# A change to a kernel

A Trainium2 kernel in raw Bass. Each change is traced through the code before it is run; then its result is given, and at the end why.

## The kernel

This version passes the check below. Parts that the changes do not touch are left out, as marked.

~~~python
import concourse.bass as bass
import numpy as np
from concourse import mybir
from contextlib import ExitStack
F32, F16, BF16, U32, I32 = (mybir.dt.float32, mybir.dt.float16, mybir.dt.bfloat16, mybir.dt.uint32,
                            mybir.dt.int32)
ALU = mybir.AluOpType
ACT = mybir.ActivationFunctionType
AX = mybir.AxisListType
class Count:
    def __init__(self, sem):
        self.sem, self.n = sem, 0
# ... lines 13 to 15 left out
def build(nc, A, out):
    P = 128
    B, S, D = A["x"].shape
    KEYS = A["ctx_1024"].shape[1]
    TOKENS = B * S
    TILES = TOKENS // P
    E, _, F = A["L0_ffn_W1"].shape
    K = 2
    FC = F // P
    GT = 4
    GROUPS = TILES // GT
# ... lines 27 to 29 left out
    REGION = TOKENS + P
    SLOT_TILES = K * TOKENS // P + E - 1
    SPARE = E - 1
    TRASH = (E + SPARE) * P
    PACK = 8
    PACKS = -(-SLOT_TILES // PACK)
    AHEAD = GROUPS // 2
    WHOLE = -(-(AHEAD * GT * K * P - E * (P - 1)) // P) // PACK * PACK
# ... lines 38 to 48 left out
    with ctx:
        def sb(name, shape, dt=F32):
            return ctx.enter_context(nc.sbuf_tensor(name, shape, dt))
        def signal(name):
            return ctx.enter_context(nc.semaphore(name))
        bank = [ctx.enter_context(nc.psum_tensor(f"bank{i}", [P, 512], F32)) for i in range(8)]
        slots = nc.dram_tensor("slot_rows", (E * REGION + SPARE * P, ROW), F16).ap()
        slot_words = slots.bitcast(U32)
# ... lines 57 to 73 left out
        zero_rows = sb("zero_rows", [P, E + SPARE, ROW], F16)
# ... lines 75 to 103 left out
        sdT = [sb(f"sdT{n}", [c, P]) for n, c in enumerate((FIRST, TILES - FIRST))]
# ... lines 105 to 119 left out
        w2_rows = sb("w2_rows", [2, E * D])
        c2 = sb("c2", [P, E * D])
        w1_last = [t[:, n * F:(n + 1) * F] for t in (w2_mean, c2) for n in range(E * D // F)] + [
            t[:, 0:E * P].bitcast(F32) for t in w2l]
        g2 = sb("g2", [P, E * D])
        be2_diag = sb("be2_diag", [2 * GT * E, GT * D])
        ss = sb("ss", [P, 2 * FC + 1])
        gmax = sb("gmax", [P, 1])
        bound = sb("bound", [P, 2])
        top_exp = sb("top_exp", [P, 2])
        half_exp = sb("half_exp", [P, 2], U32)
        sc_exp = sb("sc_exp", [P, 2], U32)
        sc = sb("sc", [P, 2])
        squared = sb("squared", [P, 2])
        epsS = sb("epsS", [P, 2])
        st1a = sb("st1a", [P, TILES, 6])
        apart, apart2, within = (sb(name, [P, TILES]) for name in ("apart", "apart2", "within"))
        st = sb("st", [P, GT, 6])
        mv = sb("mv", [P, GT, 2])
        ve1, y1, yy1, vyy1, z1, rstd1, nrstd1, dev1 = (sb(name, [P, TILES]) for name in (
            "ve1", "y1", "yy1", "vyy1", "z1", "rstd1", "nrstd1", "dev1"))
        ve2, y2, yy2, vyy2, z2, rstd2, nmr2 = (sb(name, [P, GT]) for name in (
            "ve2", "y2", "yy2", "vyy2", "z2", "rstd2", "nmr2"))
        guess0 = sb("guess0", [P, 1])
        xT = [sb(f"xT{n}", [P, GT * P]) for n in range(2)]
        smax = sb("smax", [P, GT])
        nmax = sb("nmax", [P, GT])
        ex = sb("ex", [P, GT, KEYS])
        prob = sb("prob", [P, GT, KEYS])
        psum_ = sb("psum_", [P, GT])
        rsum = sb("rsum", [P, GT])
        pT = sb("pT", [P, 2, P])
        xt = sb("xt", [P, GT, D])
        lg0 = sb("lg0", [P, GT, E])
        lg = sb("lg", [P, GT, E])
        top = sb("top", [P, TILES, 8])
        topi = sb("topi", [P, GT, 8], U32)
        oh = sb("oh", [P, GROUPS, K, GT, E])
        mask = [sb(f"mask{n}", [P, GT * E], BF16) for n in range(2)]
        pick = sb("pick", [P, K, GT * E])
        pos = sb("pos", [P, 2, K, GT], U32)
        pay = [sb(f"pay{n}", [P, K, GT, ROW], F16) for n in range(2)]
        gd = sb("gd", [P, TILES])
        ge_ = sb("ge_", [P, TILES])
        gs = sb("gs", [P, TILES])
        gate = sb("gate", [P, K, TILES])
        shares = sb("shares", [P, K, GROUPS, GT, E])
        partsT = zero_rows[:, :, :].rearrange("p n r -> p (n r)")[0:2 * GT * E, 0:GROUPS * P].bitcast(F32)
        cnti = sb("cnti", [P, (LEVELS - 1) * E], I32)
        nti = sb("nti", [P, (LEVELS - 1) * E], I32)
        level = sb("level", [P, (LEVELS + 1) * E])
        of_two = sb("of_two", [P, (LEVELS + 1) * E - 1])
        of_four = sb("of_four", [P, (LEVELS + 1) * E - 3])
        whole = level[:, E:2 * E]
        ntri = sb("ntri", [P, E, E])
        ends_at = sb("ends_at", [P, RUNS])
        steps = sb("steps", [P, 2, RUNS])
        ended = sb("ended", [P, RUNS])
        added = sb("added", [P, 2, RUNS])
        place = sb("place", [P, 2, 2])
        row_tab = sb("row_tab", [1, SLOT_TILES], U32)
        packed = sb("packed", [1, PACKS], U32)
        tail = sb("tail", [1, E], U32)
        NX = 11
# ... lines 184 to 189 stand in the diff
        vo_all = vo[:, :, :].rearrange("p c d -> p (c d)")
        squares = vo_all[:, 0:2 * P + 1]
        s2, vv = ([sb(f"{name}_{n}", [P, 1]) for n in range(4)] for name in ("s2", "vv"))
        sd, rs = ([sb(f"{name}_{n}", [P, 2]) for n in range(4)] for name in ("sd", "rs"))
        u, ur = ([cxT[:, n * D:(n + 1) * D] for n in range(at, at + 3)] for at in (0, 3))
        rg = [sb(f"rg_{n}", [P, 1]) for n in range(4)]
        st2 = [sb(f"st2_{n}", [P, 6]) for n in range(4)]
        mv2 = [sb(f"mv2_{n}", [P, 2]) for n in range(4)]
        w_ = [cx[:, n, :] for n in range(3)]
        z = [vo_all[:, n * D:(n + 1) * D] for n in range(3, 3 + NZ)] + [cx[:, n, :] for n in range(3, 3 + NW - NZ)]
        w2_flat = w2f[:, :, :].rearrange("p c d -> p (c d)")
        HG = GROUPS // 2
        ya = [t[:, n * GT * D:(n + 1) * GT * D].rearrange("p (i d) -> p i d", i=GT)
              for t in (w1f, w2_flat) for n in range(GROUPS)]
        ya = [ya[K * g:K * g + K] for g in range(GROUPS)]
        H = E // 2
        WK, WQ, WV, WO = (w4[:, q, :] for q in range(4))
        psX, psH, psY = bank[0:2], bank[2:5], bank[5:8]
        N_TAB = PACKS * PACK
        REGION_TILES = REGION // P
        def flat(name):
            return A[name].rearrange("e f -> (e f)")
        def row1(name):
            return A[name].rearrange("(o n) -> o n", o=1)
        def repeat(row, n):
            return row.rearrange("p (a d) -> p a d", a=1).to_broadcast([1, n, row.shape[1]])
        def cols(t, e_):
            return t[:, e_ * F:(e_ + 1) * F]
        def by_expert(t):
            return t[:, :].rearrange("p (e f) -> p e f", f=WS)[:, :, 0:P]
        def unit(t, n):
            return by_expert(t[n % FC])[:, n // FC * H:(n // FC + 1) * H, :]
        def unit_in(t, n):
            return t.rearrange("p (e c f) -> p e c f", e=E, c=FC)[:, n // FC * H:(n // FC + 1) * H, n % FC, :]
        def of_chunk(t, c):
            return t.rearrange("p (e c f) -> p e c f", e=E, c=FC)[:, :, c, :]
        LAG1, LAG2 = 2, 4
        def sd1(j):
            return sd[(j + LAG1) % 4][:, 0:1]
        def rs1(j):
            return rs[(j + LAG1) % 4][:, 0:1]
        def sd2(j):
            return sd[(j + LAG2) % 4][:, 1:2]
        def rs2(j):
            return rs[(j + LAG2) % 4][:, 1:2]
        def rooted(p):
            return p - LAG1 + 1
        def hi_all(j):
            return hl[j % 3][:, :, 0, :]
        def lo_all(j):
            return hl[j % 3][:, :, 1, :]
        SHARE_AT = 16
        offsets_at = {SHARE_AT + 4 + 2 * g: g for g in range(2)}
        def offset_bank(g):
            if g < 2:
                return psX[g]
            return psH[(SLOT_TILES - 5 + g) % 3] if g < 5 else psY[(SLOT_TILES - 8 + g) % 3]
        def group_done(g):
            return (max(g + 1, AHEAD) * GT * K * P + E * (P - 1)) // P
        def place_bank(n):
            return bank[0] if n == 0 else bank[4]
        def half(t, h):
            return t[:, h * H * D:(h + 1) * H * D]
        def attn(b, q):
            return bank[3 + b][:, q * (D + E):(q + 1) * (D + E)]
        def group(t, g):
            return t[:, g * GT:(g + 1) * GT, :]
        def by_place(i):
            return i % 2 * 2 + i // 2
        def per_key(t):
            return t.rearrange("p (i a) -> p i a", a=1).to_broadcast([P, GT, KEYS])
        base = bank[5][:, 64:64 + GT * E]
        rows_by = bank[5][:, 128:128 + (LEVELS - 1) * E]
        def pairs(t):
            return t.rearrange("p (b q) d -> p b q d", q=2)
        def as_row(ap, n):
            return ap.rearrange("p (a e) -> p a e", a=1).to_broadcast([ap.shape[0], n, ap.shape[1]])
        ld_wkq, ld_wv, ld_wo, ld_bq, ld_bvo, ld_br, ld_b1, ld_gb, ld_b2, ld_g2, ld_be2 = (
# ... lines 268 to 274 stand in the diff
            "ones_ready", "ident_ready", "zeros_ready", "constants"))
        PE_SETUP = ("wr_mean", "wkq", "ctxT0", "key_col", "wo", "keys0", "key_bias0", "ctxT1", "sdT0", "wvo",
                    "values0", "key_bias1", "keys1", "gains", "sdT1", "values1", "values2")
        ACT_SETUP = ("ctxT0", "key_col", "wo", "keys0", "key_bias0", "sdT0", "ctxT1", "wvo", "vb", "values0",
                     "key_bias1", "keys1", "sdT1", "values1", "values2")
        p_setup, c_setup, c_exp, c_wrc, c_wkq, s_var1, s_guess1, s_sd, s_sel = (signal(n) for n in (
            "pe_setup", "act_setup", "exp_loaded", "wr_centred", "wkq_centred", "var1_eps", "rstd1_guess", "sd1",
            "bias_rows"))
        def from_pe(eng, step):
            eng.wait_ge(p_setup, PE_SETUP.index(step) + 1)
        def from_act(eng, step):
            eng.wait_ge(c_setup, ACT_SETUP.index(step) + 1)
        def ends(sem, order, step, done, ins):
            assert order[len(done)] == step
            done.append(step)
            ins.then_inc(sem, 1)
        q_wkq = signal("chain_wkq")
        p_xT, s_xT, p_score, s_smax, s_prob, s_norm, p_pT, s_pT, p_attn, s_var, s_x2, s_guess2, s_xt, s_hi, s_lo, \
            s_mask, p_rank, s_pos, p_base = (signal(n) for n in (
                "pe_xT", "xT", "pe_score", "nmax", "exp", "normed", "pe_pT", "pT", "pe_attn", "var2", "x2",
                "rstd2_guess", "xt", "pay_hi", "pay_lo", "mask", "pe_rank", "pos", "pe_base"))
        s_copy = [signal(f"pay_copy{n}") for n in range(2)]
        s_sc = [signal(f"scatter{n}") for n in range(2)]
        q_stat, q_root1, q_root2, q_max, q_sum, q_top, q_pos, q_scale, q_tab, q_gate = (signal(n) for n in (
            "chain_stat", "chain_root1", "chain_root2", "chain_max", "chain_sum", "chain_top", "chain_pos",
            "chain_scale", "chain_tables", "chain_gate"))
        s_diff, s_gexp, s_gated, s_gate = (signal(n) for n in ("gate_diff", "gate_exp", "gates_in_rows", "gates"))
        s_diag, s_share, p_share, s_shareT, p_off = (signal(n) for n in (
            "be2_diag", "shares", "pe_shares", "sharesT", "pe_offsets"))
        s_gm, s_ss, s_ss3, p_tot, s_tot, s_scale, s_w1x = (signal(n) for n in (
            "gains", "square_sums", "gain_square", "pe_totals", "totals", "scale", "w1_less_last"))
        p_rows, s_rows_, st_sums, ld_off, s_c2, p_low, s_low = (signal(n) for n in (
            "pe_w2_rows", "w2_rows", "w2_sums", "ld_offset", "c2", "pe_low", "low_copied"))
        ld_mean = [signal(f"ld_mean{h}") for h in range(2)]
        s_w2c, s_w2h, s_w2l, s_w1h, s_w1l = (signal(n) for n in (
            "w2_centred", "w2_hi", "w2_lo", "w1_hi", "w1_lo"))
        s_tail, s_zero = signal("tails"), signal("zeroed")
        s_place, p_place, s_tab = (signal(n) for n in ("places", "pe_places", "tables"))
        p_h, s_rh, s_rl, p_y, s_hsum, s_s2, s_vv, s_std1, s_u, s_ur, s_st2, s_ag2, s_std2, s_w, \
            s_rs, s_z = (signal(n) for n in (
                "pe_h", "r_hi", "r_lo", "pe_y", "sum", "square_diag", "var1", "std1",
                "affine", "relu2", "stats2", "aggr2", "std2", "gained", "rstd", "z"))
        s_row = [signal(f"rows{n}") for n in range(NX)]
        s_ans = [signal(f"answer{n}") for n in range(NZ)]
        s_rg = signal("gate_over_sd")
        s_word = [signal(f"words{n}") for n in range(NS)]
        s_backs = [signal(f"back{n}") for n in range(3)]
        s_back_last = signal("back_last_second")
        s_back = [s_backs[max(g - GROUPS + 3, 0)] for g in range(GROUPS)]
        q_res, s_res, s_out = (signal(n) for n in ("chain_result", "result", "stored"))
        def scattered(n):
# ... lines 326 to 331 stand in the diff
                  6: {10: (12,), 11: (13,), 12: (14,), 13: (15,), 21: (16, 17, 18, 19)},
                  7: {1: (20,), 2: (21,), 3: (22,), 4: (23,), 5: (24,), 6: (25,), 7: (26,), 8: (27,), 10: (28,), 11: (29,),
                      12: (30,), 13: (31,)}}
        UP_LO = {7: {14: (3,)}, 8: {4: (4,), 6: (5,), 8: (6,), 10: (7,)}}
        DOWN_SQUARES = {1: (0, 1), 2: (2, 3)}
        UP_SQUARES_MID, UP_SQUARES = {4: (1,)}, {3: (0,), 4: (2, 3)}
        UP_HI = {5: (0, 1, 2), 6: (3, 4, 5, 6)}
        DOWN_HI = {7: (1, 2, 3)}
        UP_BY_PE, DOWN_BY_PE = 3, 4
        FIRST_BY_PE = (2, 3, 4)
        block = ctx.enter_context(nc.Block())
        def pack_regs(eng, first, last):
            regs = [eng.alloc_register(f"pack{q}") for q in range(first, last)]
            eng.load(regs, packed[0:1, first:last])
            return [eng.snap(r, min_val=0, max_val=P * ((1 << (BITS * PACK)) - 1)) for r in regs]
        def column(eng, reg, j):
            return eng.snap((reg >> (BITS * (j % PACK))) & ((E - 1) * P), min_val=0, max_val=(E - 1) * P)
        @block.sync
        def sync(eng):
            for h in range(2):
                tiles = slice(h * CTX_TILES // 2, (h + 1) * CTX_TILES // 2)
                eng.dma_start(cx[:, tiles, :], ctx_in[:, tiles, :]).then_inc(ld_ctx[h], 16)
            eng.dma_start(bcol[:, 0:1], A["L0_xattn_bq"].rearrange("(p o) -> p o", o=1)).then_inc(ld_bq, 16)
            def tokens(g):
                eng.dma_start(x[:, g * GT:(g + 1) * GT, :].rearrange("p (b q) d -> p b (q d)", q=2),
                              x_in[:, 2 * g:2 * g + 2, :]).then_inc(ld_x[g], 16)
            for g in range(GROUPS):
                tokens(g)
            eng.dma_start(gb[0:NB, :], flat("L0_ffn_g1").rearrange("(c p) -> c p", p=P)).then_inc(ld_gb, 16)
            eng.dma_start(gb[NB:2 * NB, :], flat("L0_ffn_be1").rearrange("(c p) -> c p", p=P)).then_inc(ld_gb, 16)
            for h in range(2):
                eng.dma_start(w1f[:, h * H * F:(h + 1) * H * F].rearrange("p (e f) -> p e f", e=H),
                              A["L0_ffn_W1"][h * H:(h + 1) * H].rearrange("e d f -> d e f")).then_inc(ld_w1[h], 16)
            for h in range(2):
                eng.dma_start(w2f[:, h * H * FC:(h + 1) * H * FC, :],
                              A["L0_ffn_W2"][h * H:(h + 1) * H].rearrange("e (c p) d -> p (e c) d", p=P)
                              ).then_inc(ld_w2[h], 16)
            for e_ in range(E):
                eng.dma_start(w1_last[e_], A["L0_ffn_W1"][e_, D - 1:D, :].to_broadcast([P, F])
                              ).then_inc(ld_w1[e_ // H], 16)
            eng.dma_start(b2row[:, :], flat("L0_ffn_b2").rearrange("(o n) -> o n", o=1)).then_inc(ld_b2, 16)
            eng.wait_ge(s_diag, 1)
            for n in range(2):
                for i in range(GT):
                    row = (n * GT + i) * E
                    eng.dma_start(be2_diag[row:row + E, i * D:(i + 1) * D], A["L0_ffn_be2"]).then_inc(ld_be2, 16)
            def rows_of(regs, table, first, least, most):
                n = min(len(regs), table.shape[1] - first)
# ... lines 380 to 395 stand in the diff
                    eng.wait_ge(s_tab, 1)
                    for n in range(2):
                        eng.wait_ge(s_sc[n], scattered(AHEAD - 2 + n))
                    for j in range(NX):
                        tile_rows(j)
                eng.wait_ge(s_lo, g + 1)
                eng.dma_start(pay[g % 2][:, 1, :, 0:2 * D], pay[g % 2][:, 0, :, 0:2 * D]).then_inc(s_copy[g % 2], 16)
                if g in (3, 4):
                    h = g - 3
                    eng.wait_ge(s_rows_, h + 1)
                    eng.dma_start(half(w2_sums, h), half(w2_rows, h)).then_inc(st_sums, 16)
                    eng.wait_ge(st_sums, 16 * (h + 1))
                    eng.dma_start(half(w2_mean, h), half(w2_sums[0:1, :], h).to_broadcast([P, H * D])
                                  ).then_inc(ld_mean[h], 16)
                    eng.dma_start(half(c2, h), half(w2_sums[1:2, :], h).to_broadcast([P, H * D])).then_inc(ld_off, 16)
                if g > 0:
                    continue
                for h in range(2):
                    eng.wait_ge(ld_w1[h], 16 * (1 + H))
                eng.dma_start(w1f[D - 1:D, :], flat("L0_ffn_b1").rearrange("(o n) -> o n", o=1)).then_inc(ld_b1, 16)
                eng.wait_ge(s_const, 1)
                eng.dma_start(slots[E * REGION:, :].rearrange("(n p) r -> p n r", p=P), zero_rows[:, E:, :]
                              ).then_inc(s_zero, 16)
                eng.dma_start(g2[:, :], flat("L0_ffn_g2").rearrange("(o n) -> o n", o=1).to_broadcast([P, E * D])
                              ).then_inc(ld_g2, 16)
            def answers_back(g):
                done = min(group_done(g), SLOT_TILES)
                for j in range(done - NZ, done):
                    eng.wait_ge(s_ans[j % NZ], answered(j))
                for k in range(K):
                    eng.dma_start(ya[g][k].rearrange("p (b q) d -> p b (q d)", q=2), ans_v[k, g]).then_inc(
                        s_back_last if g == GROUPS - 1 and k else s_back[g], 16)
            back_at = {}
            for g in range(GROUPS - 2):
                back_at[min(max(max(back_at, default=0) + 2, group_done(g) + NX + 8), SLOT_TILES - 1)] = g
            for j in range(NX, SLOT_TILES):
                if j == NX:
                    eng.wait_ge(s_tail, 1)
                    tails = rows_of(regs[0:E] if NX // E % 2 else regs[E:], tail[:, :], 0, 0, (E - 1) * REGION + TOKENS)
                    for e_ in range(E):
                        eng.dma_start(slots[bass.ds(tails[e_], P), :], zero_rows[:, e_, :]).then_inc(s_zero, 16)
                if j == WHOLE:
                    eng.wait_ge(s_zero, 16 * (E + 1))
                    for n in range(2):
# ... lines 440 to 447 stand in the diff
                eng.wait_ge(s_res, GROUPS + b)
                eng.dma_start(out_v[:, 2 * GROUPS - 2 + b:2 * GROUPS - 1 + b, :, :],
                              pairs(ya[GROUPS - 1][1])[:, b:b + 1, :, :]).then_inc(s_out, 16)
            eng.wait_ge(s_out, 16 * (GROUPS + 1))
        @block.gpsimd
        def gpsimd(eng):
            eng.memset(ones[:, :], 1.0).then_inc(s_ones, 1)
            eng.wait_ge(s_ones, 1)
            eng.affine_select(out=ident[:, :], in_=ones[:, :], compare_op=ALU.is_equal, fill=0.0, base=0,
                              pattern=[[-1, P]], channel_multiplier=1).then_inc(s_ident, 1)
            eng.memset(ones16[:, :], 1.0)
            eng.memset(onesb[:, :], 1.0)
            eng.memset(guess0[:, :], 0.5 * LN2 * (BIAS - 0.043)).then_inc(s_ones, 1)
            for n in range(2):
                eng.memset(second[:, n:n + 1], float(n))
            eng.memset(be2_diag[:, :], 0.0).then_inc(s_diag, 1)
            eng.memset(zero_rows[:, :, :], 0.0).then_inc(s_zeros, 1)
            for n in range(2):
                eng.memset(pay[n][:, 0, :, D - 1:D], 1.0)
                eng.memset(pay[n][:, 0, :, 2 * D - 1:2 * D], 0.0)
            for n in range(4):
                eng.memset(sd[n][:, :], 1.0)
            for c in range(FC):
                eng.memset(w2h[c][:, :].rearrange("p (e f) -> p e f", f=WS)[:, :, P:], 1.0)
            eng.iota(iota_e[:, :, :], [[0, GT], [1, E]], base=0, channel_multiplier=0,
                     allow_small_or_imprecise_dtypes=True)
            eng.iota(home_row[:, :, :, :], [[TOKENS, K], [S, B], [1, 2]], base=TRASH, channel_multiplier=2)
            eng.iota(slot_at[:, :], [[P, N_TAB]], base=0, channel_multiplier=0, allow_small_or_imprecise_dtypes=True)
            eng.iota(slot_col[:, :], [[WHOLE, 2]], base=0, channel_multiplier=1, allow_small_or_imprecise_dtypes=True)
            eng.memset(level[:, 0:E], 0.0)
            for n in range(LEVELS):
                last = n == LEVELS - 1
                eng.memset(region_step[:, n * E:(n + 1) * E - 1], float(REGION_TILES))
                eng.memset(region_step[:, (n + 1) * E - 1:(n + 1) * E], float(-REGION_TILES * (E - 1)))
                eng.memset(steps[:, 1, n * E:(n + 1) * E - 1], 1.0)
                eng.memset(steps[:, 1, (n + 1) * E - 1:(n + 1) * E], 0.0 if last else float(1 - E))
            for n in range(2):
                eng.memset(top_exp[:, n:n + 1], float(BIAS + SC_TOP[n]))
            for k in range(PACK):
                eng.memset(digits[:, :, k:k + 1], float(P << (BITS * k)))
            eng.iota(region0[:, :], [[REGION, E]], base=0, channel_multiplier=0, allow_small_or_imprecise_dtypes=True)
            eng.memset(twos[:, :], 2.0).then_inc(s_ones, 1)
            eng.wait_ge(s_ones, 3)
            eng.affine_select(out=ident16[:, :], in_=ones16[:, :], compare_op=ALU.is_equal, fill=0.0, base=0,
                              pattern=[[-1, P]], channel_multiplier=1)
            for n in range(2):
                eng.affine_select(out=square_mask[n][:, 1:P + 1], in_=ones[:, :], compare_op=ALU.is_equal, fill=0.0,
                                  base=0, pattern=[[-1, P]], channel_multiplier=1)
                eng.affine_select(out=square_mask[n][:, P + 1:], in_=twos[:, :], compare_op=ALU.is_equal, fill=0.0,
                                  base=0, pattern=[[-1, P]], channel_multiplier=1)
            eng.wait_ge(s_zeros, 1)
            eng.iota(zero_rows[:, :, 2 * D:].bitcast(U32)[:, :, 0], [[P, E + SPARE]], base=0, channel_multiplier=1)
            eng.affine_select(out=below[:, :], in_=onesb[:, :], compare_op=ALU.is_gt, fill=0.0, base=0,
                              pattern=[[1, P]], channel_multiplier=-1)
            eng.affine_select(out=not_below[:, :], in_=onesb[:, :], compare_op=ALU.is_ge, fill=0.0, base=0,
                              pattern=[[-1, P]], channel_multiplier=1)
            eng.affine_select(out=digits[:, :, :], in_=digits[:, :, :], compare_op=ALU.is_equal, fill=0.0, base=0,
                              pattern=[[-PACK, D_PACKS], [-1, PACK]], channel_multiplier=1)
            eng.affine_select(out=tri[:, :, :], in_=ones[:, 0:E * E].rearrange("p (a b) -> p a b", a=E),
                              compare_op=ALU.is_ge, fill=0.0, base=0, pattern=[[1, E], [-1, E]],
                              channel_multiplier=0).then_inc(s_const, 1)
            for n in range(2):
                c, first = (FIRST, 0) if n == 0 else (TILES - FIRST, FIRST)
                from_act(eng, f"key_bias{n}")
                for b in range(c // 2):
                    of_tile = kb[0:c, first // 2 + b:first // 2 + b + 1, :].to_broadcast([c, 2, KEYS])
                    t = eng.affine_select(out=kb_tile[n][:, 2 * b:2 * b + 2, :], in_=of_tile, compare_op=ALU.is_equal,
                                          fill=0.0, base=-2 * b, pattern=[[-1, 2], [0, KEYS]], channel_multiplier=1)
                t.then_inc(s_sel, 1)
            def payload_out(g, k, i):
                if i == 0 and k == 0:
                    eng.wait_ge(s_pos, g + 1)
                    eng.wait_ge(s_lo, g + 1)
                    eng.wait_ge(s_gated, g + 1)
                if i == 0 and k == 1:
                    eng.wait_ge(s_copy[g % 2], 16 * (g // 2 + 1))
                eng.indirect_dma_start(
                    slot_words, bass.IndirectOffsetOnAxis(ap=pos[:, g % 2, k, i:i + 1], axis=0),
                    pay[g % 2][:, k, i, :].bitcast(U32), None).then_inc(s_sc[g % 2], 16)
            for g in range(GROUPS):
                for k in range(K):
                    for i in range(GT):
                        if g < GROUPS - 1 or k == 0:
# ... lines 531 to 537 stand in the diff
                    z[j % NW], None).then_inc(s_ans[j % NZ], 16)
            regs = [eng.alloc_register(f"word_row{n}") for n in range(2 * E)]
            rows = []
            def words(j):
                if j == 0:
                    eng.wait_ge(s_tab, 1)
                    for n in range(2):
                        eng.wait_ge(s_sc[n], scattered(AHEAD - 2 + n))
                if j == WHOLE:
                    eng.wait_ge(s_tab, 2)
                    eng.wait_ge(s_zero, 16 * (E + 1))
                    for n in range(2):
                        eng.wait_ge(s_sc[n], scattered(GROUPS - 2 + n))
                if j % E == 0:
                    half_regs = regs[j // E % 2 * E:(j // E % 2 + 1) * E]
                    table = row_tab[0:1, 0:WHOLE] if j < WHOLE else row_tab[0:1, :]
                    n = min(E, table.shape[1] - j)
                    eng.load(half_regs[0:n], table[:, j:j + n])
                    rows[:] = [eng.snap(r, min_val=0, max_val=E * REGION + (SPARE - 1) * P) for r in half_regs[0:n]]
                if j >= NW:
                    eng.wait_ge(s_ans[(j - NW) % NZ], answered(j - NW))
                eng.dma_start(words_of[:, j % NW, :], slot_words[bass.ds(rows[j % E], P), D:]).then_inc(s_word[j % NS], 16)
            for j in range(LEAD):
                words(j)
# ... lines 562 to 568 stand in the diff
        @block.tensor
        def tensor(eng):
            def mm(dst, lhsT, rhs, start=True, stop=True):
                return eng.matmul(dst, lhsT, rhs, start=start, stop=stop)
            def mm_beside(dst, lhsT, rhs, start=False):
                return eng.matmul(dst, lhsT, rhs, start=start, stop=False, skip_group_check=True)
            done = []
            def ctxT(h):
                eng.wait_ge(ld_ctx[h], 16)
                for c in range(4):
                    t = eng.transpose(bank[2 + h][:, c * P:(c + 1) * P], cx[:, h * 4 + c, :], ident[:, :])
                ends(p_setup, PE_SETUP, f"ctxT{h}", done, t)
            def keys(h):
                from_act(eng, "vb" if h else "ctxT0")
                to = bank[7 if h else 4][:, :]
                ends(p_setup, PE_SETUP, f"keys{h}", done, mm(to, wkq[:, :], cxT[:, h * 512:(h + 1) * 512]))
            def key_bias(h):
                from_act(eng, "ctxT1" if h else "key_col")
                ends(p_setup, PE_SETUP, f"key_bias{h}", done,
                     mm(bank[5][0:TILES, :], kb_col[:, :], cxT[:, h * 512:(h + 1) * 512]))
            def sd_rows(n):
                eng.wait_ge(s_sd, n + 1)
                tiles = slice(0, FIRST) if n == 0 else slice(FIRST, TILES)
                if n == 0:
                    from_act(eng, "ctxT0")
                c = tiles.stop - tiles.start
                ends(p_setup, PE_SETUP, f"sdT{n}", done,
                     eng.transpose(bank[2][0:c, 256:256 + P], dev1[:, tiles], ident[:, :]))
            def values(v):
                tiles = range(3 * v, min(3 * v + 3, CTX_TILES))
                from_act(eng, ("vb", "keys1", "values1")[v])
                if v == 2:
                    eng.wait_ge(s_tot, 1)
                to = bank[7 if v == 1 else 6][:, 0:len(tiles) * (D + E)]
                mm(to, ones[0:1, :], repeat(vb_row[:, :], len(tiles)), stop=False)
                for c, n in enumerate(tiles):
                    t = mm(to[:, c * (D + E):(c + 1) * (D + E)], cxT[:, n * P:(n + 1) * P], wvo[:, :], False,
                           n == tiles[-1])
                ends(p_setup, PE_SETUP, f"values{v}", done, t)
            def xT_(g):
                eng.wait_ge(ld_x[g], 16)
                for i in range(GT):
                    t = eng.transpose(bank[0][:, i * P:(i + 1) * P], x[:, g * GT + i, :], ident[:, :])
                t.then_inc(p_xT, 1)
            def score_bias(g):
                n, first = (0, 0) if g * GT < FIRST else (1, FIRST)
                if g in (0, FIRST // GT):
                    eng.wait_ge(s_sel, n + 1)
                    from_act(eng, f"sdT{n}")
                mm(bank[1][:, 0:GT * KEYS], sdT[n][:, :],
                   kb_tile[n][:, g * GT - first:(g + 1) * GT - first, :].rearrange("p i k -> p (i k)"), stop=False)
            def score_of(g, tiles):
                eng.wait_ge(s_xT, g + 1)
                for i in tiles:
                    b = 2 * g + i // 2
                    t = mm(bank[1][:, i * KEYS:(i + 1) * KEYS], xT[g % 2][:, i * P:(i + 1) * P],
                           kq[:, b * KEYS:(b + 1) * KEYS], False, i == GT - 1)
                if GT - 1 in tiles:
                    t.then_inc(p_score, 1)
            def skip(g):
                if g >= 1:
                    eng.wait_ge(s_x2, g)
                for i in range(GT):
                    mm_beside(attn(i // 2, i % 2), xT[g % 2][:, i * P:(i + 1) * P], ident_wr[:, :], i % 2 == 0)
# ... lines 633 to 641 left out
            def attend(g):
                eng.wait_ge(s_pT, g + 1)
                for i in range(GT):
                    b, q = i // 2, i % 2
                    rows = slice(b * KEYS, (b + 1) * KEYS)
                    t = mm_beside(attn(b, q), pT[rows, q, :], vo[rows, g, :])
# ... lines 648 to 859 left out
            def chunk(t, j, c, n=P):
                return t[c][:, bass.ds(off[j], n)]
# ... lines 862 to 875 left out
            def offset_sums(g):
# ... lines 877 to 879 left out
                elif 2 <= g < 5:
                    eng.wait_ge(s_rl, SLOT_TILES - 4 + g)
                elif g >= 5:
                    eng.wait_ge(s_u, SLOT_TILES - 7 + g)
# ... lines 884 to 902 left out
            for p in range(SLOT_TILES):
                down_hi(p)
                if p + 2 < SLOT_TILES:
                    addresses(p + 2)
                if p + 2 < SLOT_TILES:
# ... lines 908 to 916 left out
        def scalar(eng):
# ... lines 918 to 1056 left out
                    w_rows_copy(1)
                if n < GROUPS - 1:
                    xT_copy(n + 1)
                for c in UP_SQUARES_MID.get(n, ()):
                    square_sum(0, w1f[:, :], w1l, c)
                if 2 < n < GROUPS:
                    pT_copy(n)
                xt_(n - 1)
                if n == 2:
                    pT_copy(2)
                pay_hi(n - 1)
                gate_exp(n - 1)
                if n == 1:
                    pT_copy(1)
                if n < GROUPS:
                    x2_copy(n)
                if n == 1:
                    sd_rows(1)
                if n == 4:
                    w_rows_copy(0)
                if n == 1:
                    eng.wait_ge(ld_w2[0], 16)
                    eng.wait_ge(ld_w2[1], 16)
                for c in DOWN_SQUARES.get(n, ()):
                    square_sum(1, w2_flat, w1h, c)
                if n == min(UP_SQUARES):
                    eng.wait_ge(ld_b1, 16)
                    eng.wait_ge(s_w1x, E)
                for c in UP_SQUARES.get(n, ()):
                    square_sum(0, w1f[:, :], w1l, c)
                if n == min(UP_HI):
                    eng.wait_ge(s_scale, 1)
                    scaled_ident()
                if n == 7:
                    w_up_low(0)
                    c2_scaled()
                for e_ in UP_HI.get(n, ()):
                    w_up(e_)
                for e_ in DOWN_HI.get(n, ()):
                    w_down(e_)
            def share_copy():
                eng.wait_ge(p_share, 1)
                eng.wait_ge(s_zero, 16 * (E + 1))
                copy(partsT, psX[0][0:2 * GT * E, :]).then_inc(s_shareT, 1)
            def relu1(j):
                eng.wait_ge(p_h, j + 1)
                eng.activation(hi_all(j), psH[j % 3][:, :].rearrange("p (c n) -> p c n", c=FC), ACT.Relu
                               ).then_inc(s_rh, 1)
            def sum_(j):
                eng.wait_ge(p_y, j + 1)
                eng.activation(square_mask[j % 2][:, 0:1], psY[j % 3][:, D:D + 1], ACT.Copy, scale=-1.0 / F
                               ).then_inc(s_hsum, 1)
            def clipped(j):
                eng.wait_ge(s_s2, j + 1)
                eng.activation(vv[j % 4][:, :], s2[j % 4][:, :], ACT.Relu).then_inc(s_vv, 1)
            def std1(j):
                eng.wait_ge(s_vv, j + 1)
                eng.activation(sd1(j), vv[j % 4][:, :], ACT.Sqrt, bias=epsS[:, 0:1], scale=1.0 / F
                               ).then_inc(s_std1, 1)
            def relu2(j):
                eng.wait_ge(s_u, j + 1)
                eng.activation(ur[j % 3], u[j % 3], ACT.Relu).then_inc(s_ur, 1)
            def std2(j):
                eng.wait_ge(s_ag2, j + 1)
# ... lines 1121 to 1127 stand in the diff
                eng.wait_ge(s_rg, j + 1)
                eng.activation(z[j % NW], w_[j % 3], ACT.Copy, scale=rg[j % 4][:, :]).then_inc(s_z, 1)
            w_down_low(0)
            w_down(4)
            w_down_low(1)
            w_down(5)
            w_down(6)
            w_down(7)
            w_down_low(2)
            w_down_low(3)
            relu1(0)
            relu1(1)
            eng.activation(y1[:, 0:1], ones[:, 0:1], ACT.Sqrt)
            for p in range(SLOT_TILES + LAG2):
                if 0 < p and p + 1 < SLOT_TILES:
                    relu1(p + 1)
                if 0 <= p - 5 < SLOT_TILES - 4:
                    scaled(p - 5)
                if 0 <= p - 4 < SLOT_TILES:
                    gate_share(p - 4)
                if 0 <= p - 2 < SLOT_TILES:
                    relu2(p - 2)
                if 0 <= p - 3 < SLOT_TILES:
                    std2(p - 3)
                if 0 <= p - 1 < SLOT_TILES:
                    clipped(p - 1)
                if p < SLOT_TILES:
                    sum_(p)
                if p - 4 >= SLOT_TILES - 4:
                    scaled(p - 4)
                if 0 <= p - 1 < SLOT_TILES:
                    std1(p - 1)
                if p == SHARE_AT + 1:
                    share_copy()
            for g in range(GROUPS - 1):
                eng.wait_ge(s_res, g + 1)
                eng.dma_start(out_v[:, 2 * g:2 * g + 2, :, :], pairs(ya[g][1])).then_inc(s_out, 16)
        @block.vector
        def vector(eng):
            stat, root1, root2, smx, sums, tops, poss, scl, tabs, gat = (Count(q) for q in (
                q_stat, q_root1, q_root2, q_max, q_sum, q_top, q_pos, q_scale, q_tab, q_gate))
            def wkq_centred():
                wkq_ = Count(q_wkq)
                from_pe(eng, "wr_mean")
                eng.scalar_tensor_tensor(out=ident_wr[:, D:], in0=bank[6][:, 256:256 + E], scalar=-1.0 / D, in1=wr[:, :],
                                         op0=ALU.mult, op1=ALU.add).then_inc(c_wrc, 1)
                from_pe(eng, "wkq")
                wkq_.up(eng.bn_stats(wkq_st[:, :], bank[0][:, 0:D]))
                eng.wait_ge(wkq_.sem, wkq_.n)
                wkq_.up(eng.bn_aggr(wkq_mv[:, :], wkq_st[:, :]))
                eng.wait_ge(wkq_.sem, wkq_.n)
                eng.tensor_scalar(wkq[:, :], bank[0][:, 0:D], wkq_mv[:, 0:1], SCALE, ALU.subtract, ALU.mult
                                  ).then_inc(c_wkq, 1)
            def stats1(g):
                eng.wait_ge(ld_x[g], 16)
                for i in range(GT):
                    n = g * GT + i
                    t = eng.bn_stats(st1a[:, n, :], x[:, n, :])
                stat.up(t)
            def newton(k, v, y_, yy, vyy, z, r):
                a = y_ if k < 3 else z
                if k % 3 == 0:
                    return eng.tensor_tensor(yy, a, a, ALU.mult)
# ... lines 1191 to 1385 left out
            def words(n):
                first, last = ((0, WHOLE), (WHOLE, SLOT_TILES))[n]
# ... lines 1388 to 1557 left out
            def columns(j):
                off[j] = column(eng, regs[j // PACK], j)
                for t in (c2, g2):
                    eng.lower_ap(t[:, bass.ds(off[j], D)])
            def affine(j):
                eng.wait_ge(s_rs, rooted(j + LAG1))
                eng.scalar_tensor_tensor(out=u[j % 3], in0=psY[j % 3][:, 0:D], scalar=rs1(j),
                                         in1=c2[:, bass.ds(off[j], D)], op0=ALU.mult, op1=ALU.add).then_inc(s_u, 1)
# ... lines 1566 to 1571 left out
            def gained(j):
                eng.wait_ge(s_ag2, j + 1)
                if j + LAG2 - 1 >= SLOT_TILES:
                    eng.wait_ge(s_z, j - 2)
                eng.scalar_tensor_tensor(out=w_[j % 3], in0=ur[j % 3], scalar=mv2[j % 4][:, 0:1],
                                         in1=g2[:, bass.ds(off[j], D)], op0=ALU.subtract, op1=ALU.mult).then_inc(s_w, 1)
            def roots(p):
                if p - LAG1 < SLOT_TILES:
# ... lines 1580 to 1583 left out
            for p in range(SLOT_TILES + LAG2):
                if p < SLOT_TILES:
# ... lines 1586 to 1592 left out
                if 0 <= p - 2 < SLOT_TILES:
# ... lines 1594 to 1596 left out
                if 0 <= p - 3 < SLOT_TILES:
                    bstats2(p - 3)
                if 0 <= p - 2 < SLOT_TILES:
                    affine(p - 2)
                if 0 <= p - 3 < SLOT_TILES:
                    aggr2(p - 3)
                if 0 <= p - 1 < SLOT_TILES:
                    square_sums(p - 1)
                if 0 <= p - 3 < SLOT_TILES:
# ... lines 1606 to 1665 left out
~~~

## The check

Each version is built for the chip and then run in the instruction-level simulator with its race detector on. The run must end, and the outputs must be finite and agree with the reference within bounds. A version can fail by a data race, a semaphore race, a deadlock, NaN or inf, wrong values, a read of memory that it has not written, or a refusal by the build. The simulator fills memory that was never written with NaN and refuses most reads of bytes that still belong to an earlier tile.

## Change 1, to the kernel above

~~~diff
--- before.py
+++ after.py
@@ -184,6 +184,7 @@
         NZ = 5
         xsT = [kb_room[:, n * P:(n + 1) * P].bitcast(F16).rearrange("p (h t) -> p h t", h=2) for n in range(NX)]
         NW, NS, LEAD = 2 * NZ, 8, 2
+        LATE, BEHIND = SLOT_TILES - 17, 8
         words_of = sb("words_of", [P, NW, 2], U32)
         hl = [kq[:, n * F:(n + 1) * F].bitcast(F16) for n in range(2)] + [sb("hl2", [P, 2 * F], F16)[:, :]]
         hl = [t.rearrange("p (c n t) -> p c n t", c=FC, n=2) for t in hl]
@@ -268,7 +269,7 @@
             signal("ld_" + n) for n in (
                 "wkq", "wv", "wo", "bq", "bvo", "br", "b1", "gb", "b2", "g2", "be2"))
         ld_ctx = [signal(f"ld_ctx{h}") for h in range(2)]
-        ld_x = [signal(f"ld_x{g}") for g in range(GROUPS)]
+        ld_x = [signal(f"ld_x{g}_late_words{g}") for g in range(GROUPS)]
         ld_w1 = [signal(f"ld_w1_{h}") for h in range(2)]
         ld_w2 = [signal(f"ld_w2_{h}") for h in range(2)]
         s_ones, s_ident, s_zeros, s_const = (signal(n) for n in (
@@ -326,6 +327,11 @@
             return 16 * K * GT * (n // 2 + 1)
         def answered(j):
             return 16 * (j // NZ + 1)
+        def words_landed(eng, j):
+            if j < LATE:
+                eng.wait_ge(s_word[j % NS], 16 * (j // NS + 1))
+            else:
+                eng.wait_ge(ld_x[(j - LATE) % GROUPS], 16 * ((j - LATE) // GROUPS + 2))
         LESS_LAST = {2: {2: (0,), 16: (1,), 17: (2,), 21: (3,)}, 3: {3: (4,), 5: (5,), 7: (6,), 9: (7,)}}
         CENTRE = {5: {10: (0,), 11: (1,), 12: (2,), 13: (3,), 14: (4,), 15: (5,), 17: (6,), 18: (7,), 19: (8,), 20: (9,),
                       21: (10, 11)},
@@ -380,16 +386,23 @@
                 eng.load(regs[0:n], table[0:1, first:first + n])
                 return [eng.snap(r, min_val=least, max_val=most) for r in regs[0:n]]
             regs = [eng.alloc_register(f"row{n}") for n in range(2 * E)]
-            rows = []
+            place_of = {}
             def tile_rows(j):
                 if j >= NX:
                     eng.wait_ge(p_h, j - NX + 1)
                 if j % E == 0:
                     half_regs = regs[j // E % 2 * E:(j // E % 2 + 1) * E]
                     table = row_tab[:, 0:WHOLE] if j < WHOLE else row_tab[:, :]
-                    rows[:] = rows_of(half_regs, table, j, 0, E * REGION + (SPARE - 1) * P)
-                here = bass.ds(rows[j % E], P)
+                    rows = rows_of(half_regs, table, j, 0, E * REGION + (SPARE - 1) * P)
+                    place_of.update({j + n: row for n, row in enumerate(rows)})
+                here = bass.ds(place_of[j], P)
                 eng.dma_start_transpose(xsT[j % NX], slots[here, 0:2 * D]).then_inc(s_row[j % NX], 16)
+            def late_words(j):
+                eng.wait_ge(s_ans[(j - NW) % NZ], answered(j - NW))
+                if j >= LATE + GROUPS:
+                    eng.wait_ge(s_rg, j - GROUPS + 1)
+                eng.dma_start(words_of[:, j % NW, :], slot_words[bass.ds(place_of[j], P), D:]
+                              ).then_inc(ld_x[(j - LATE) % GROUPS], 16)
             for g in range(GROUPS):
                 if g == GROUPS - 1:
                     eng.wait_ge(p_score, GROUPS)
@@ -440,8 +453,12 @@
                         eng.wait_ge(s_sc[n], scattered(GROUPS - 2 + n))
                     eng.wait_ge(s_tab, 2)
                 tile_rows(j)
+                if j - BEHIND >= LATE:
+                    late_words(j - BEHIND)
                 if j in back_at:
                     answers_back(back_at[j])
+            for j in range(SLOT_TILES - BEHIND, SLOT_TILES):
+                late_words(j)
             for g in range(GROUPS - 2, GROUPS):
                 answers_back(g)
             for b in range(2):
@@ -531,7 +548,7 @@
                             payload_out(g, k, i)
             def answer(j):
                 eng.wait_ge(s_z, j + 1)
-                if j + NZ >= SLOT_TILES:
+                if j + NZ >= LATE:
                     eng.wait_ge(s_ans[j % NZ], answered(j - NZ))
                 eng.indirect_dma_start(
                     answers, bass.IndirectOffsetOnAxis(ap=words_of[:, j % NW, 0:1], axis=0),
@@ -562,7 +579,7 @@
             for p in range(SLOT_TILES + 4):
                 if 0 <= p - 4 < SLOT_TILES:
                     answer(p - 4)
-                if p + LEAD < SLOT_TILES:
+                if p + LEAD < LATE:
                     words(p + LEAD)
                 if p % 3 == 2 and p // 3 < GT:
                     payload_out(GROUPS - 1, 1, p // 3)
@@ -1121,7 +1138,7 @@
                 eng.activation(sd2(j), mv2[j % 4][:, 1:2], ACT.Sqrt, bias=epsS[:, 1:2]).then_inc(s_std2, 1)
             def gate_share(j):
                 eng.wait_ge(s_rs, rooted(j + LAG2))
-                eng.wait_ge(s_word[j % NS], 16 * (j // NS + 1))
+                words_landed(eng, j)
                 eng.activation(rg[j % 4][:, :], rs2(j), ACT.Copy, scale=words_of[:, j % NW, 1:2].bitcast(F32)
                                ).then_inc(s_rg, 1)
             def scaled(j):
~~~

### Trace

1. Hunks in order.
 - `LATE, BEHIND = SLOT_TILES - 17, 8` is new.
 - `ld_x` is renamed; still GROUPS semaphores.
 - `words_landed` is new: `s_word` below LATE, `ld_x` from LATE on.
 - Sync: the list `rows` becomes the dict `place_of`, and `late_words` writes `words_of[:, j % NW, :]` from `slot_words`, incrementing `ld_x`.
 - The sync loop calls `late_words(j - BEHIND)`, then a tail loop finishes them.
 - Gpsimd `answer`: its extra wait now starts at `j + NZ >= LATE`.
 - Gpsimd `words` stops at LATE.
 - Scalar `gate_share` calls `words_landed`.

2. Sizes. The tables keyed up to 8 and `(g in 3, 4)` with AHEAD = GROUPS // 2 fit GROUPS = 8 and E = 8. Then TOKENS = 4096, SLOT_TILES = 64 + 7 = 71, WHOLE = ceil(3080/128) = 25 rounded down to 24, and LATE = 54. NX = 11, NZ = 5, NW = 10, NS = 8. Late tiles are 54 to 70, seventeen in all.

3. Does every tile get its words exactly once? Gpsimd issues 0, 1, then p + 2 < 54, so 0 to 53. Sync issues `late_words(j - 8)` for j = 62 to 70, giving 54 to 62, and the tail `range(63, 71)` gives 63 to 70. The cover is complete with no repeat.

4. Do the counts of `ld_x` match? The token load brings each to 16. Tile 54 goes to index 0 and waits for 16*(0+2) = 32. Tile 61 uses index 7, value 32. Tile 62 uses index 0, value 48; tile 69 uses index 7, value 48; tile 70 uses index 0, value 64. Each equals 16 times the DMAs issued on that semaphore.

5. Can two DMAs fill one `ld_x` count together? The Trainium skill, DMA page, warns that two in flight on one semaphore can pass a wait early. For j = 54 to 61 the earlier DMA is the token load, waited for by `xT_` on TensorE and `stats1` on VectorE. Sync reaches j = 62 only after `p_h` waits and, in `late_words`, an answer that follows scalar and vector work. For j = 62, `wait_ge(s_rg, 55)` requires `gate_share(54)`, which itself waited for 32. For j = 70 it requires 63, so `gate_share(62)` waited for 48. Each older count is met and consumed before the next increment is issued.

6. Do the registers still hold the row when `late_words` uses it? Tiles 48 to 55 use half 0 and 56 to 63 use half 1. At j = 62 and 63, `late_words(54)` and `(55)` use the values in `place_of` that were snapped from half 0, loaded at 48. At j = 64, `tile_rows(64)` reloads half 0 with min(8, 71-64) = 7 rows, and afterwards `late_words(56)` uses the value snapped from half 1. Tiles 57 to 63 also use values snapped from half 1, with no load at 72. Tiles 64 to 70 use values snapped from half 0 as loaded at 64. Tile 55 is used one trip before the reload. The `tails` load at j = 11 uses `regs[0:E]`, and half 0 is reloaded at 16 before any further use.

7. Overwriting `words_of`. Slot j % 10 last held tile j-10, read by `gate_share(j-10)` and as offsets by `answer(j-10)`. `late_words` waits `s_ans[(j - NW) % NZ]` at `answered(j - NW)`; j = 54 gives index 4, value 16*(44//5+1) = 144. The answer followed `s_z`, which followed the scalar read. Both readers are therefore done.

8. Could that count be met early by increments of `answer(j-5)`? Formerly `words(j)` on gpsimd stood before `answer(j-5)` in the same queue. That barrier is gone for j >= 54. Tile 49 shares index 4 with 44; 49 + 5 = 54 >= LATE, so `answer(49)` waits for 144 before issuing. `answer(48)` at p = 52 comes after `words(53)` at p = 51, which waited for `answered(43)`. The two ranges meet without a gap, and the same wait covers `answers_back`, whose last values for 66 to 70 are at the end of each semaphore.

9. Does anything protect `z[j % NW]`, since `scaled` waits only for `s_rg`? Its earlier reader is the DMA of `answer(j-10)`. `gate_share(j)` waits for the words of j, and those are issued only after `answered(j-10)`. On sync the same chain runs: `s_ans` wait, DMA, `ld_x`, scalar wait, `z` write. For j = 70, `answer(60)` is complete before word 70 is fetched. The removed gpsimd wait is replaced in full.

10. DRAM reads. At j == WHOLE sync waits for `s_zero` at 16*(E+1), both `s_sc` at their last values and `s_tab` 2. All rows are written before `late_words(54)` reads them. The operand is the one gpsimd used: P rows, columns `D:`, U32 to U32, so no cast; a plain copy is legal on HWDGE by the skill's DMA page. That page also says a transpose next to ordinary DMAs needs nothing.

11. Can sync block the tiles it feeds? At j = 62, `tile_rows(62)` is out and `late_words(54)` needs answer 44, whose words came from gpsimd. `late_words(62)` at j = 70 needs `gate_share(54)`, at scalar p = 58; before it scalar needs `relu1(59)`, whose rows are out. `back_at` is 58, 60, 62, 64, 66, 70. At j = 70 `answers_back(5)` has done = 7160//128 = 55 and waits for answers 50 to 54; words 54 went out at j = 62, and `scaled(54)` at p = 59 needs only `relu1(60)`. At j = 66, done = 47 needs nothing late. In the tail, `late_words(70)` needs answer 60 and `gate_share(62)`, both supplied earlier. No cycle appears.

12. Gpsimd: `answer(j)` reads `words_of` offsets after `s_z`, which follows `gate_share(j)` and so the landed words. This holds transitively for the sync DMA too. Its early use of `s_word` is unchanged: `words(53)` is the last, and scalar waits for 16*(53//8+1) = 112 on index 5, seven increments (5, 13, ..., 53).

13. Retained values: `place_of` keeps 71 snapped values instead of 8, while `off[j]` on other engines is likewise filled per tile; whether `snap` consumes a register is not stated by the Trainium skill. No printed line makes it a fault.

14. Weighing: the riskiest new access is the `words_of` overwrite with the z reuse behind it, closed by the `s_ans` wait in `late_words` together with `if j + NZ >= LATE`. Semaphore reuse is closed by the `s_rg` wait. The forecast is a pass, with some doubt left for unseen lines.

Verdict before the run: it passes the check (chance of passing: 85 in 100).

### Result

The version passed the check. It also gave the right result on a Trainium2 chip.

## Why change 1 passed

A near version failed with a semaphore race:

~~~text
SemaphoreRace: Pool (I-2023) increments semaphore 238:answer4 from 144 to 160 and is not ordered after SP (I-11994)'s wait for it >= 144, which can be met by Pool (I-1971) (incremented it to 144) and also by this update: on hardware the wait may pass after either.
~~~

From that version to this one:

~~~diff
--- before.py
+++ after.py
@@ -549,5 +549,5 @@
             def answer(j):
                 eng.wait_ge(s_z, j + 1)
-                if j + NZ >= SLOT_TILES:
+                if j + NZ >= LATE:
                     eng.wait_ge(s_ans[j % NZ], answered(j - NZ))
                 eng.indirect_dma_start(
~~~

The easiest place to break was the reuse of `s_ans`. `late_words(54)` on sync waits for `s_ans[4]` at `answered(44)` = 144, so that the write to `words_of` slot 4 follows the DMA of `answer(44)`. Tile 49 raises the same semaphore from 144 to 160. In the kernel before the change, gpsimd's own `words(54)` made that wait ahead of `answer(49)` in the same queue. Moving the fetch to sync removed the barrier from gpsimd.

The line `if j + NZ >= LATE:` restores it: from j = 49 on, `answer(j)` waits for `answered(j - NZ)` before issuing. The near version kept `if j + NZ >= SLOT_TILES:`, which begins only at j = 66. The message names `answer4`, 144 to 160, and SP's wait for >= 144. By count, Pool I-2023 is `answer(49)` and I-1971 is `answer(44)`.

The rule that decides the case is the one behind the message: a wait that a later increment can also meet is a race when that increment is ordered neither after the wait nor after the increments that the wait counted. The Trainium skill's DMA page gives the chip side: two DMAs in flight on one semaphore can fill a count before the first has fully landed.

The other reuses hold too. `eng.wait_ge(s_rg, j - GROUPS + 1)` orders each second and third late use of an `ld_x` semaphore (tiles 62 to 70).

The trace in hindsight. The forecast was right. Step 8 decided it: it asked whether `answer(49)` could meet the count of 144, noted that the gpsimd barrier was gone for j >= 54, and closed it with the new wait. The near version's message confirms both the index and the value. The sizes in step 2 (GROUPS = 8, E = 8) were inferred from printed tables, because the input shapes are not printed; the message's semaphore `answer4` at 144 agrees with LATE = 54. The doubt in step 13 about retained `snap` values is settled as far as this build and both runs go: the kernel built, passed and gave the right result on the chip. Whether the near version would go wrong on a chip was not run.

To carry over. When a DMA and its wait move to another engine's queue, check whether that wait also held back later increments of the same semaphore on the old queue, and recount the first tile from which a replacement wait is needed.
